# A change to a kernel

A Trainium2 kernel in raw Bass. Each change is traced through the code before it is run; then its result is given, and at the end why.

## The inputs

From the reference program:

~~~python
kernel_name = 'mk_adj_ffn_d1_adj_r2_de0453'
_drawn_inputs = setup_inputs
def setup_inputs(seed: int=0):
    np.random.seed(seed)
    _w = jnp.asarray
    def _rec_inputs():
        import jax
        import jax.numpy as jnp
        _gk = jax.random.key(seed)
        x = -0.000929 + 1 * jax.random.normal(jax.random.fold_in(_gk, 1), (128, 64, 256), jnp.float32)
        _a = jax.random.bernoulli(jax.random.fold_in(_gk, 2), 0.0625, (64, 64))
        adj = _a.astype(jnp.int32)
        return (x, adj)
    x, adj = _rec_inputs()
    def _L0_gnn_setup():
        import jax, jax.numpy as jnp
        import numpy as np
        B, K, DIN, DOUT = (32, 64, 256, 256)
        key = jax.random.key(seed)
        k1, k2, k3, k4 = jax.random.split(key, 4)
        x = jax.random.normal(k1, (B, K, DIN), dtype=jnp.float32)
        adj = jax.random.randint(k2, (K, K), 0, 2, dtype=jnp.int32)
        W = jax.random.normal(k3, (DOUT, 2 * DIN), dtype=jnp.float32) * 0.02
        b = jax.random.normal(k4, (DOUT,), dtype=jnp.float32) * 0.02
        return {'x': x, 'adj': adj, 'W': W, 'b': b}
    _L0_gnn_all = _L0_gnn_setup()
    _L0_gnn_in = {k: v for k, v in _L0_gnn_all.items() if k in ('W', 'b')}
    del _L0_gnn_all
    def _L0_ffn_setup():
        import jax, jax.numpy as jnp
        import numpy as np
        NUM_EXPERTS = 8
        TOP_K = 2
        key = jax.random.key(seed)
        ks = jax.random.split(key, 5)
        B, N, E, H, X = (8, 1024, 256, 384, NUM_EXPERTS)
        s_in = 0.02
        return {'x': jax.random.normal(ks[0], (B, N, E), dtype=jnp.float32), 'Wg': jax.random.normal(ks[1], (E, X), dtype=jnp.float32) * s_in, 'bg': jnp.zeros((X,), dtype=jnp.float32), 'W1': jax.random.normal(ks[2], (X, E, H), dtype=jnp.float32) * (1.0 / np.sqrt(E)), 'b1': jnp.zeros((X, H), dtype=jnp.float32), 'W2': jax.random.normal(ks[3], (X, H, E), dtype=jnp.float32) * (1.0 / np.sqrt(H)), 'b2': jnp.zeros((X, E), dtype=jnp.float32)}
    _L0_ffn_all = _L0_ffn_setup()
    _L0_ffn_in = {k: v for k, v in _L0_ffn_all.items() if k in ('Wg', 'bg', 'W1', 'b1', 'W2', 'b2')}
    del _L0_ffn_all
    return {'x': x, 'adj': adj, 'L0_gnn_W': _L0_gnn_in['W'], 'L0_gnn_b': _L0_gnn_in['b'], 'L0_ffn_Wg': _L0_ffn_in['Wg'], 'L0_ffn_bg': _L0_ffn_in['bg'], 'L0_ffn_W1': _L0_ffn_in['W1'], 'L0_ffn_b1': _L0_ffn_in['b1'], 'L0_ffn_W2': _L0_ffn_in['W2'], 'L0_ffn_b2': _L0_ffn_in['b2']}
def setup_inputs(seed=0):
    import zlib
    import numpy as np
    out = dict(_drawn_inputs(seed))
    spreads = {'L0_ffn_bg': (0.0, 0.1), 'L0_ffn_b1': (0.0, 0.324), 'L0_ffn_b2': (0.0, 0.1)}
    factors = {}
    for name, (base, spread) in spreads.items():
        noise = np.random.default_rng([zlib.crc32(name.encode()), seed]).standard_normal(out[name].shape)
        drawn = base * np.exp(spread * noise) if base else spread * noise
        out[name] = jnp.asarray(drawn.astype(out[name].dtype))
    for name, factor in factors.items():
        out[name] = (out[name] * factor).astype(out[name].dtype)
    return out
~~~

## The kernel

This version passes the check below. Parts that the changes do not touch are left out, as marked.

~~~python
def build(nc, x, adj, adj_t, gnn_wt, gnn_b, wg, bg, w1, b1_t, w2, b2, consts_f, consts_h, out):
    from contextlib import ExitStack
    import concourse.bass as bass
    from concourse import mybir
    F32, F16, BF16 = mybir.dt.float32, mybir.dt.float16, mybir.dt.bfloat16
    I32, U32 = mybir.dt.int32, mybir.dt.uint32
    ALU = mybir.AluOpType
    ACT = mybir.ActivationFunctionType
    AX_X = mybir.AxisListType.X
    ds = bass.ds
    P = 128
    B, NODES, D = x.shape
    TOKENS = B * NODES
    TILES = TOKENS // P
    EXPERTS, _, H = w1.shape
    GROUP = 4
    GROUPS = TILES // GROUP
    DC, HC = D // P, H // P
    EPS = 1e-5
    X_SCALE = 256.0
    W_SCALE = 1024.0
    H_SCALE = 64.0
    BLOCK = 256
    HALVES = BLOCK // P
    LIST_ROWS = TOKENS + BLOCK
    BLOCKS = 2 * TOKENS // BLOCK + EXPERTS
    ZERO_LIST = EXPERTS * LIST_ROWS
    ROWS = ZERO_LIST + BLOCK
    ROW32 = D + EXPERTS
    ROW16 = 2 * ROW32
    NOWHERE = 1 << 20
    RING = 4 * GROUP
    WCOLS = DC * H
    WRING = 4
    col = 0
    cols = {}
    for name, n in (("ident", P), ("iota", 2 * GROUP * EXPERTS), ("list_start", GROUP * EXPERTS),
                    ("token", TILES), ("mask", 3), ("mask3", 1), ("block_row", BLOCKS), ("block", BLOCKS),
# ... lines 39 to 41 left out
    NCF = col
    lists = nc.dram_tensor("lists", [ROWS, ROW32], I32).ap()
    lists16 = lists.bitcast(F16)
    parts = nc.dram_tensor("parts", [2 * TOKENS, D], F32).ap()
    with ExitStack() as ctx:
        def sb(name, shape, dt):
            return ctx.enter_context(nc.sbuf_tensor(name, shape, dt))
        def sem(name):
            return ctx.enter_context(nc.semaphore(name))
        bank = [ctx.enter_context(nc.psum_tensor(f"bank{i}", [P, 512], F32)) for i in range(8)]
# ... lines 52 to 57 left out
        X = sb("X", [P, TILES * D], F32)
        cf = sb("cf", [P, NCF], F32)
        ch = sb("ch", [P, 2 * P], F16)
        def const(name):
            a, n = cols[name]
            return cf[:, a:a + n]
# ... lines 64 to 82 left out
        mv1 = sb("mv1", [P, GROUP * 2], F32)
        mv2 = sb("mv2", [P, GROUP * 2], F32)
        sd1 = sb("sd1", [P, GROUP], F32)
        sd2 = sb("sd2", [P, GROUP], F32)
        rs1 = sb("rs1", [P, TILES], F32)
        nm1 = sb("nm1", [P, TILES], F32)
        rs2 = sb("rs2", [P, TILES], F32)
        nm2 = sb("nm2", [P, TILES], F32)
        xf1 = sb("xf1", [P, 2 * D], F32)
        xn1 = sb("xn1", [P, 2 * 2 * D], F16)
        z = sb("z", [P, 2 * 2 * D], F32)
        xf2 = sb("xf2", [P, 2 * D], F32)
        row = sb("row", [P, RING * ROW32], I32)
# ... lines 96 to 104 left out
        before = sb("before", [P, EXPERTS], F16)
# ... lines 106 to 110 left out
        w_in = sb("w_in", [P, WRING * WCOLS], F32)
        w_sc = sb("w_sc", [P, WCOLS], F32)
        cuts = sb("cuts", [P, 4 * EXPERTS * WCOLS], F16)
        w1h, w1l, w2h, w2l = (cuts[:, i * EXPERTS * WCOLS:(i + 1) * EXPERTS * WCOLS] for i in range(4))
# ... lines 115 to 132 left out
        HCOLS = 2 * HC * BLOCK
# ... lines 134 to 137 left out
        CR = 4
# ... lines 139 to 152 left out
        s_x = sem("s_x")
        s_bn1 = sem("s_bn1")
        s_mv1 = sem("s_mv1")
        s_sd1 = sem("s_sd1")
        s_rs1 = sem("s_rs1")
        s_nm1 = sem("s_nm1")
        s_bn2 = sem("s_bn2")
        s_mv2 = sem("s_mv2")
        s_sd2 = sem("s_sd2")
        s_rs2 = sem("s_rs2")
        s_nm2 = sem("s_nm2")
        s_hi1 = sem("s_hi1")
        s_lo1 = sem("s_lo1")
        s_nbp = sem("s_nbp")
        s_z = sem("s_z")
        s_gnn = sem("s_gnn")
        s_x1 = sem("s_x1")
# ... lines 170 to 181 left out
        s_w = [sem(f"s_w{k}") for k in range(WRING)]
        s_wsc = sem("s_wsc")
        s_wh = sem("s_wh")
# ... lines 185 to 207 left out
        x_dram = x.rearrange("b k d -> (b k) d").rearrange("(t p) d -> p t d", p=P)
        out_dram = out.rearrange("b k d -> (b k) d").rearrange("(t p) d -> p t d", p=P)
        X3 = X[:, :].rearrange("p (t d) -> p t d", d=D)
        N_CONST = 11
        def in_loop(s):
            return not isinstance(s, int)
        def has(s, g):
            return in_loop(s) or 0 <= g < GROUPS
        def has_tile(s, t):
            return in_loop(s) or 0 <= t < TILES
        def wait(eng, semaphore, value):
            if not isinstance(value, int) or value > 0:
                eng.wait_ge(semaphore, value)
        def apart(eng, s):
            if in_loop(s):
                eng.sem_inc(s_apart, 1)
        def ring(g):
            return (g % (RING // GROUP)) * GROUP
        block = ctx.enter_context(nc.Block())
        @block.sync
        def _(sp):
            sp.dma_start(X3[:, 0:GROUP, :], x_dram[:, 0:GROUP, :]).then_inc(s_x, 16)
            sp.wait_ge(s_adjz, 1)
            sp.dma_start(adjt_i[0:NODES, 0:NODES], adj_t).then_inc(s_adj, 16)
            sp.dma_start(adjt_i[NODES:P, NODES:P], adj_t).then_inc(s_adj, 16)
            sp.dma_start(adj_i[0:NODES, :], adj).then_inc(s_adj, 16)
            sp.dma_start(adj_i[NODES:P, :], adj).then_inc(s_adj, 16)
            for g in range(1, 4):
                sp.wait_ge(s_x, 16 * g)
                sp.dma_start(X3[:, g * GROUP:(g + 1) * GROUP, :],
                             x_dram[:, g * GROUP:(g + 1) * GROUP, :]).then_inc(s_x, 16)
            def transposes(g):
                for j in range(GROUP):
                    t = g * GROUP + j
                    sp.wait_ge(s_lo2, t + 1)
                    apart(sp, g)
                    wait(sp, s_sp, t - GROUP + 1)
                    apart(sp, g)
                    sp.dma_start_transpose(
                        gT[:, j * 2 * D:(j + 1) * 2 * D].rearrange("p (c t) -> p c t", t=P),
                        row16[:, ds((ring(g) + j) * ROW16, 2 * D)]).then_inc(s_gT[j], 16)
            def load_and_transpose(g):
                sp.wait_ge(s_x, (g + 4) * 16)
                sp.dma_start(X3[:, ds((g + 4) * GROUP, GROUP), :],
                             x_dram[:, ds((g + 4) * GROUP, GROUP), :]).then_inc(s_x, 16)
                transposes(g)
            load_and_transpose(0)
            with sp.Fori(1, GROUPS - 4) as g:
                load_and_transpose(g)
            with sp.Fori(GROUPS - 4, GROUPS) as g:
                transposes(g)
            sp.wait_ge(s_zeros, 1)
            sp.wait_ge(s_tables, 1)
# ... lines 261 to 269 left out
            def load_rows(b, k):
                r = sp.value_load(start[0:1, ds(b, 1)], min_val=0, max_val=ROWS - BLOCK)
                wait(sp, s_hp, HC * (b - 1))
                sp.dma_start_transpose(
                    xT[:, k * 2 * DC * BLOCK:(k + 1) * 2 * DC * BLOCK]
                    .rearrange("p (c t) -> p c t", t=BLOCK),
                    lists16[ds(r, BLOCK), 0:2 * D]).then_inc(s_xT[k], 16)
            def load_dest(b, k, n):
                r = sp.value_load(start[0:1, ds(b, 1)], min_val=0, max_val=ROWS - BLOCK)
                e = sp.value_load(owner[0:1, ds(b, 1)], min_val=0, max_val=EXPERTS - 1)
                wait(sp, s_part[k], 16 * HALVES * n)
                sp.dma_start(dest[:, k * HALVES:(k + 1) * HALVES],
                             lists[ds(r, BLOCK), ds(e + D, 1)].rearrange("(h p) c -> p (h c)", p=P),
                             allow_slow_non_contiguous=True).then_inc(s_dest[k], 16)
# ... lines 284 to 299 left out
            def part_load(g, k):
                wait(sp, s_sum, (g - CR + 1) * GROUP)
                a = k * 2 * GROUP * D
                for r in range(2):
                    sp.dma_start(pt[:, a + r * GROUP * D:a + (r + 1) * GROUP * D]
                                 .rearrange("p (t d) -> p t d", d=D),
                                 ranks[:, r, ds(g * GROUP, GROUP), :]).then_inc(s_pt[k], 16)
# ... lines 307 to 312 left out
        def _(pool):
# ... lines 314 to 319 left out
            def w_load(k):
                e, which = k % EXPERTS, k // EXPERTS
                src = (w1_dram, w2_dram)[which][:, e]
                a = (k % WRING) * WCOLS
                pool.dma_start(w_in[:, a:a + WCOLS].rearrange("p (c h) -> p c h", h=src.shape[2]),
                               src).then_inc(s_w[k % WRING], 16)
# ... lines 326 to 329 left out
            nc.gpsimd.tensor_copy(bpart[:, 0:D], bb[:, :]).then_inc(s_bias, 1)
            pool.wait_ge(s_bias, 1)
            nc.gpsimd.tensor_tensor(brest[:, 0:D], bb[:, :], bpart[:, 0:D], ALU.subtract).then_inc(s_bias, 1)
            pool.wait_ge(s_bias, 2)
            nc.gpsimd.tensor_copy(bpart[:, D:2 * D], brest[:, 0:D]).then_inc(s_bias, 1)
            pool.wait_ge(s_bias, 3)
            nc.gpsimd.tensor_tensor(brest[:, D:2 * D], brest[:, 0:D], bpart[:, D:2 * D],
                                    ALU.subtract).then_inc(s_bias, 1)
            pool.wait_ge(s_bias, 4)
            nc.gpsimd.tensor_copy(bpart[:, 2 * D:3 * D], brest[:, D:2 * D]).then_inc(s_bias, 1)
            pool.wait_ge(s_bias, 5)
            nc.gpsimd.tensor_scalar(bmask[:, 0:D], bpart[:, 0:D], m[:, 0:1], 1.0, ALU.mult, ALU.mult)
            nc.gpsimd.tensor_scalar(bmask[:, D:2 * D], bpart[:, D:2 * D], m[:, 1:2], 1.0,
                                    ALU.mult, ALU.mult).then_inc(s_bias, 1)
            pool.wait_ge(s_bias, 6)
            nc.gpsimd.tensor_tensor(bmask[:, 0:D], bmask[:, 0:D], bmask[:, D:2 * D], ALU.add).then_inc(s_bias, 1)
            pool.wait_ge(s_bias, 7)
            nc.gpsimd.tensor_scalar(bmask[:, D:2 * D], bpart[:, 2 * D:3 * D], m[:, 2:3], 1.0,
                                    ALU.mult, ALU.mult).then_inc(s_bias, 1)
            pool.wait_ge(s_bias, 8)
            nc.gpsimd.tensor_tensor(bias_rows[:, :], bmask[:, 0:D], bmask[:, D:2 * D], ALU.add).then_inc(s_bias, 1)
            for k in range(2 * EXPERTS):
                e, which = k % EXPERTS, k // EXPERTS
                a = (k % WRING) * WCOLS
                hi = (w1h, w2h)[which][:, e * WCOLS:(e + 1) * WCOLS]
                lo = (w1l, w2l)[which][:, e * WCOLS:(e + 1) * WCOLS]
                pool.wait_ge(s_w[k % WRING], 16 * (k // WRING + 1))
                wait(pool, s_wl, k)
                nc.gpsimd.tensor_scalar(w_sc[:, :], w_in[:, a:a + WCOLS], W_SCALE, 1.0,
                                        ALU.mult, ALU.mult).then_inc(s_wsc, 1)
                pool.wait_ge(s_wsc, k + 1)
                if k + WRING < 2 * EXPERTS:
                    w_load(k + WRING)
                nc.gpsimd.tensor_copy(hi, w_sc[:, :]).then_inc(s_wh, 1)
                pool.wait_ge(s_wh, k + 1)
                nc.gpsimd.tensor_tensor(lo, w_sc[:, :], hi, ALU.subtract).then_inc(s_wl, 1)
            def scatters(g, k):
                pool.wait_ge(s_place, g + 1)
                apart(pool, g)
                for j in range(GROUP):
                    slot = k * GROUP + j
                    for r in range(2):
                        pool.indirect_dma_start(
                            out=lists,
                            out_offset=bass.IndirectOffsetOnAxis(
                                ap=place[:, 2 * slot + r:2 * slot + r + 1], axis=0),
                            in_=row[:, slot * ROW32:(slot + 1) * ROW32], in_offset=None,
                        ).then_inc(s_scat[k], 16)
            NR = RING // GROUP
            PER = 16 * 2 * GROUP
            def scattered(n, k):
                pool.wait_ge(s_scat[k], PER * (n + 1))
                pool.sem_inc(s_free, 1)
            scatters(0, 0)
# ... lines 384 to 386 left out
            with pool.Fori(1, GROUPS // NR) as n:
                scatters(n * NR, 0)
                scattered(n - 1, NR - 1)
                for k in range(1, NR):
                    scatters(n * NR + k, k)
                    scattered(n, k - 1)
            pool.wait_ge(s_scat[NR - 1], PER * (GROUPS // NR))
            pool.sem_inc(s_listed, 1)
            def part_scatter(b, k, n):
# ... lines 396 to 410 left out
        def _(act):
# ... lines 412 to 423 left out
            act.wait_ge(s_const, 16 * N_CONST)
            def step(s, j):
                tau = GROUP * s + j
                if j == 3 and has(s, s + 1):
                    g = s + 1
                    act.wait_ge(s_mv1, GROUP * (g + 1))
                    nc.scalar.activation(sd1[:, :], mv1[:, 1:2 * GROUP:2], ACT.Sqrt,
                                         bias=const("eps"), scale=1.0 / X_SCALE ** 2).then_inc(s_sd1, 1)
                if j == 2 and has(s, s - 1):
                    g = s - 1
                    act.wait_ge(s_mv2, GROUP * (g + 1))
                    nc.scalar.activation(sd2[:, :], mv2[:, 1:2 * GROUP:2], ACT.Sqrt,
                                         bias=const("eps"), scale=1.0 / X_SCALE ** 2).then_inc(s_sd2, 1)
                if has_tile(s, tau):
                    k = j % 2
                    src = X[:, ds(tau * D, D)]
                    act.wait_ge(s_nm1, s + 1)
                    wait(act, s_lo1, tau - 1)
                    wait(act, s_nbp, tau - 1)
                    nc.scalar.activation(xf1[:, k * D:(k + 1) * D], src, ACT.Identity,
                                         bias=nm1[:, ds(tau, 1)], scale=rs1[:, ds(tau, 1)])
                    nc.scalar.activation(xn1[:, k * 2 * D:k * 2 * D + D], src, ACT.Identity,
                                         bias=nm1[:, ds(tau, 1)], scale=rs1[:, ds(tau, 1)]).then_inc(s_hi1, 1)
                if has_tile(s, tau - 1):
                    k = (j + 1) % 2
                    act.wait_ge(s_nbp, tau)
                    wait(act, s_gnn, tau - 2)
                    nc.scalar.activation(z[:, k * 2 * D:(k + 1) * 2 * D], ps_nb[k][:, :], ACT.Copy,
                                         scale=1.0 / X_SCALE).then_inc(s_z, 1)
                if has_tile(s, tau - 7):
                    t = tau - 7
                    g, jj = (s - 2, j + 1) if j < 3 else (s - 1, 0)
                    k = (j + 1) % 2
                    src = X[:, ds(t * D, D)]
                    act.wait_ge(s_nm2, g + 1)
                    wait(act, s_lo2, t - 1)
                    wait(act, s_free, g - RING // GROUP + 1)
                    nc.scalar.activation(xf2[:, k * D:(k + 1) * D], src, ACT.Identity,
                                         bias=nm2[:, ds(t, 1)], scale=rs2[:, ds(t, 1)])
                    nc.scalar.activation(row16[:, ds((ring(g) + jj) * ROW16, D)], src, ACT.Identity,
                                         bias=nm2[:, ds(t, 1)], scale=rs2[:, ds(t, 1)]).then_inc(s_hi2, 1)
            for s in range(-1, 6):
                for j in range(GROUP):
                    step(s, j)
            with act.Fori(6, GROUPS - 1) as s:
                for j in range(GROUP):
                    step(s, j)
            for s in range(GROUPS - 1, GROUPS + 2):
                for j in range(GROUP):
                    step(s, j)
            def gelus(b, k):
                e = act.value_load(owner[0:1, ds(b, 1)], min_val=0, max_val=EXPERTS - 1)
                for c in range(HC):
                    act.wait_ge(s_hp, HC * b + c + 1)
                    wait(act, s_hl, HC * (b - 2) + c + 1)
                    a = (k * HC + c) * BLOCK
                    nc.scalar.activation(hf[:, a:a + BLOCK], ps_h[k][c][:, 0:BLOCK], ACT.Gelu,
                                         bias=b1s[:, ds(e * HC + c, 1)],
                                         scale=1.0 / (X_SCALE * W_SCALE)).then_inc(s_gelu, 1)
            act.wait_ge(s_tables, 2)
            gelus(0, 0)
# ... lines 485 to 489 left out
            with act.Fori(0, GROUPS) as g:
                act.wait_ge(s_sum, GROUP * (g + 1))
                act.dma_start(out_dram[:, ds(g * GROUP, GROUP), :],
                              X3[:, ds(g * GROUP, GROUP), :]).then_inc(s_out, 16)
            act.wait_ge(s_out, 16 * GROUPS)
        @block.tensor
        def _(pe):
            mm = nc.tensor.matmul
            pe.wait_ge(s_const, 16 * N_CONST)
            pe.wait_ge(s_nb, 1)
            mm(ps_place[:, 0:P], ones, nb[:, 0:P], start=True, stop=True).then_inc(s_degp, 1)
            pe.wait_ge(s_deg, 1)
            pe.wait_ge(s_nb, 2)
            pe.wait_ge(s_bias, 9)
            pe.wait_ge(s_wgr, 1)
            def step(s, j):
                tau = GROUP * s + j
                if has_tile(s, tau):
                    k = j % 2
                    pe.wait_ge(s_lo1, tau + 1)
                    wait(pe, s_z, tau - 1)
                    for c in range(DC):
                        for part in range(2):
                            a = k * 2 * D + part * D + c * P
                            last = mm(ps_nb[k][:, c * 2 * P:(c + 1) * 2 * P], xn1[:, a:a + P], nb[:, :],
                                      start=part == 0, stop=part == 1)
                    last.then_inc(s_nbp, 1)
                if has_tile(s, tau - 1):
                    k = (j + 1) % 2
                    o = ps_gnn[k][:, 0:D]
                    pe.wait_ge(s_z, tau)
                    wait(pe, s_x1, tau - 2)
                    mm(o, deg_rows[:, :], bias_rows[:, :], start=True, stop=False)
                    for c in range(DC):
                        a = k * 2 * D + c * 2 * P
                        mm(o, z[:, a:a + P], gw[:, (DC + c) * D:(DC + c + 1) * D], start=False, stop=False)
                        last = mm(o, z[:, a + P:a + 2 * P], gw[:, c * D:(c + 1) * D],
                                  start=False, stop=c == DC - 1)
                    last.then_inc(s_gnn, 1)
                if j == 0 and has(s, s - 4):
                    g = s - 4
                    pe.wait_ge(s_chose, g + 1)
                    n = EXPERTS
                    mm(ps_place[:, 0:GROUP * n], below, chose[:, :], start=True, stop=False)
                    for i in range(GROUP):
                        mm(ps_place[:, i * n:(i + 1) * n], ones, before[:, :], start=False, stop=False)
                        for q in range(i):
                            last = mm(ps_place[:, i * n:(i + 1) * n], ones, chose[:, q * n:(q + 1) * n],
                                      start=False, stop=(i, q) == (GROUP - 1, GROUP - 2))
                    last.then_inc(s_pp, 1)
                if has_tile(s, tau - 11):
                    t = tau - 11
                    g, jj = (s - 3, j + 1) if j < 3 else (s - 2, 0)
                    pe.wait_ge(s_gT[jj], 16 * (g + 1))
                    wait(pe, s_score, g)
                    o = ps_score[:, jj * EXPERTS:(jj + 1) * EXPERTS]
                    for c in range(DC):
                        hi = gT[:, jj * 2 * D + c * P:jj * 2 * D + (c + 1) * P]
                        lo = gT[:, jj * 2 * D + D + c * P:jj * 2 * D + D + (c + 1) * P]
                        wh = wg_h[:, c * EXPERTS:(c + 1) * EXPERTS]
                        wl = wg_h[:, (DC + c) * EXPERTS:(DC + c + 1) * EXPERTS]
                        mm(o, hi, wl, start=c == 0, stop=False)
                        mm(o, lo, wh, start=False, stop=False)
                        last = mm(o, hi, wh, start=False, stop=c == DC - 1)
                    last.then_inc(s_sp, 1)
# ... lines 555 to 560 left out
            for s in range(GROUPS, GROUPS + 4):
                for j in range(GROUP):
                    step(s, j)
            pe.wait_ge(s_place, GROUPS)
            mm(ps_place[:, 0:EXPERTS], ones, before[:, :], start=True, stop=True).then_inc(s_cntp, 1)
            def hidden(b, k, n):
                w0 = pe.value_load(weights_at[0:1, ds(b, 1)], min_val=0, max_val=(EXPERTS - 1) * WCOLS)
                pe.wait_ge(s_xT[k], 16 * (n + 1))
                for h in range(HC):
                    wait(pe, s_gelu, HC * (b - 2) + h + 1)
                    o = ps_h[k][h][:, 0:BLOCK]
                    for c in range(DC):
# ... lines 573 to 609 left out
        def _(dve):
# ... lines 611 to 614 left out
            v.tensor_copy(adj_f[:, :], adj_i[:, :]).then_inc(s_setup, 1)
            v.tensor_scalar(wg_s[:, :], wg_f[:, :], W_SCALE, None, ALU.mult).then_inc(s_setup, 1)
            v.memset(before[:, :], 0.0)
            dve.wait_ge(s_setup, 1)
            v.tensor_reduce(deg[:, :], adj_f[:, :], AX_X, ALU.add).then_inc(s_setup, 1)
            NW = DC * EXPERTS
            dve.wait_ge(s_setup, 2)
            v.tensor_copy(wg_h[:, 0:NW], wg_s[:, :]).then_inc(s_setup, 1)
            dve.wait_ge(s_setup, 3)
            v.tensor_scalar(nb[:, P:2 * P], const("ident"), deg[:, 0:1], None, ALU.mult).then_inc(s_nb, 1)
            dve.wait_ge(s_setup, 4)
            v.tensor_tensor(wg_h[:, NW:2 * NW], wg_s[:, :], wg_h[:, 0:NW], ALU.subtract).then_inc(s_wgr, 1)
            dve.wait_ge(s_degp, 1)
            v.tensor_scalar(deg_rows[:, :], ps_place[:, 0:P], const("mask3"), None, ALU.mult).then_inc(s_deg, 1)
            def step(s, j):
                tau = GROUP * s + j
                if j == 3 and has(s, s - 3):
                    g = s - 3
                    dve.wait_ge(s_sp, GROUP * (g + 1))
                    v.scalar_tensor_tensor(
                        out=score[:, :], in0=ps_score[:, 0:GROUP * EXPERTS],
                        scalar=1.0 / (X_SCALE * W_SCALE), in1=bg4[:, :],
                        op0=ALU.mult, op1=ALU.add).then_inc(s_score, 1)
                if has_tile(s, tau):
                    k = j % 2
                    dve.wait_ge(s_hi1, tau + 1)
                    v.tensor_tensor(xn1[:, k * 2 * D + D:(k + 1) * 2 * D], xf1[:, k * D:(k + 1) * D],
                                    xn1[:, k * 2 * D:k * 2 * D + D], ALU.subtract).then_inc(s_lo1, 1)
                if has_tile(s, tau - 2):
                    k = j % 2
                    xt = X[:, ds((tau - 2) * D, D)]
                    dve.wait_ge(s_gnn, tau - 1)
                    v.tensor_tensor(xt, ps_gnn[k][:, 0:D], xt, ALU.add).then_inc(s_x1, 1)
                if j == 3 and has(s, s + 1):
                    g = s + 1
                    dve.wait_ge(s_sd1, g + 1)
                    v.reciprocal(rs1[:, ds(g * GROUP, GROUP)], sd1[:, :]).then_inc(s_rs1, 1)
                if j == 2 and has(s, s - 1):
                    g = s - 1
                    dve.wait_ge(s_sd2, g + 1)
                    v.reciprocal(rs2[:, ds(g * GROUP, GROUP)], sd2[:, :]).then_inc(s_rs2, 1)
                if has_tile(s, tau + 5):
                    g, jj = (s + 1, j + 1) if j < 3 else (s + 2, 0)
                    dve.wait_ge(s_x, 16 * (g + 1))
                    v.bn_stats(stat1[:, (jj % 2) * 6:(jj % 2) * 6 + 6],
                               X[:, ds((tau + 5) * D, D)]).then_inc(s_bn1, 1)
                if j == 3 and has(s, s + 1):
                    g = s + 1
                    dve.wait_ge(s_rs1, g + 1)
                    v.scalar_tensor_tensor(
                        out=nm1[:, ds(g * GROUP, GROUP)], in0=mv1[:, 0:2 * GROUP:2], scalar=-1.0,
                        in1=rs1[:, ds(g * GROUP, GROUP)], op0=ALU.mult, op1=ALU.mult).then_inc(s_nm1, 1)
                if has_tile(s, tau - 2):
                    jj = (j + 2) % 4
                    dve.wait_ge(s_x1, tau - 1)
                    apart(dve, s)
                    v.bn_stats(stat2[:, (jj % 2) * 6:(jj % 2) * 6 + 6],
                               X[:, ds((tau - 2) * D, D)]).then_inc(s_bn2, 1)
                if j == 2 and has(s, s - 1):
                    g = s - 1
                    dve.wait_ge(s_rs2, g + 1)
                    v.scalar_tensor_tensor(
                        out=nm2[:, ds(g * GROUP, GROUP)], in0=mv2[:, 0:2 * GROUP:2], scalar=-1.0,
                        in1=rs2[:, ds(g * GROUP, GROUP)], op0=ALU.mult, op1=ALU.mult).then_inc(s_nm2, 1)
                if has_tile(s, tau + 5):
                    jj = (j + 1) % 4
                    if j == 3:
                        wait(dve, s_nm1, s + 2)
                    dve.wait_ge(s_bn1, tau + 6)
                    apart(dve, s)
                    v.bn_aggr(mv1[:, 2 * jj:2 * jj + 2], stat1[:, (jj % 2) * 6:(jj % 2) * 6 + 6]).then_inc(s_mv1, 1)
                if has_tile(s, tau - 8):
                    t = tau - 8
                    g, jj = s - 2, j
                    k = j % 2
                    a = (ring(g) + jj) * ROW16
                    dve.wait_ge(s_hi2, t + 1)
                    v.tensor_tensor(row16[:, ds(a + D, D)], xf2[:, k * D:(k + 1) * D],
                                    row16[:, ds(a, D)], ALU.subtract).then_inc(s_lo2, 1)
                if has_tile(s, tau - 2):
                    jj = (j + 2) % 4
                    if j == 2:
                        wait(dve, s_nm2, s)
                    dve.wait_ge(s_bn2, tau - 1)
                    apart(dve, s)
                    v.bn_aggr(mv2[:, 2 * jj:2 * jj + 2], stat2[:, (jj % 2) * 6:(jj % 2) * 6 + 6]).then_inc(s_mv2, 1)
                if j == 3 and has(s, s - 3):
                    choose(s - 3)
                if j == 1 and has(s, s - 4):
                    find_places(s - 4)
            def choose(g):
                n = EXPERTS
                dve.wait_ge(s_score, g + 1)
                apart(dve, g)
                for i in range(GROUP):
                    last = v.max(best[:, 8 * i:8 * i + 8], score[:, n * i:n * (i + 1)])
                last.then_inc(s_route, 1)
                dve.wait_ge(s_route, 5 * g + 1)
                apart(dve, g)
                for i in range(GROUP):
                    last = v.max_index(best_i[:, 8 * i:8 * i + 8], best[:, 8 * i:8 * i + 8],
                                       score[:, n * i:n * (i + 1)])
                last.then_inc(s_route, 1)
                b3 = best[:, :].rearrange("p (t k) -> p t k", k=8)
                v.tensor_tensor(gap[:, ds(g * GROUP, GROUP)], b3[:, :, 1], b3[:, :, 0], ALU.subtract)
                dve.wait_ge(s_route, 5 * g + 2)
                v.tensor_copy(best_f[:, :].rearrange("p (t r) -> p t r", r=2),
                              best_i[:, :].rearrange("p (t k) -> p t k", k=8)[:, :, 0:2]).then_inc(s_route, 1)
                dve.wait_ge(s_route, 5 * g + 3)
                v.tensor_tensor(chose2[:, :].rearrange("p (q e) -> p q e", e=n),
                                const("iota").rearrange("p (q e) -> p q e", e=n),
                                best_f[:, :].unsqueeze(2).to_broadcast([P, 2 * GROUP, n]),
                                ALU.is_equal).then_inc(s_route, 1)
                dve.wait_ge(s_route, 5 * g + 4)
                c4 = chose2[:, :].rearrange("p (t r e) -> p t r e", r=2, e=n)
                v.tensor_tensor(chose[:, :].rearrange("p (t e) -> p t e", e=n),
                                c4[:, :, 0, :], c4[:, :, 1, :], ALU.add).then_inc(s_chose, 1)
                v.scalar_tensor_tensor(
                    out=row[:, ds(ring(g) * ROW32, GROUP * ROW32)]
                    .rearrange("p (t c) -> p t c", c=ROW32)[:, :, D:ROW32],
                    in0=c4[:, :, 1, :], scalar=float(TOKENS),
                    in1=const_token(g).unsqueeze(2).to_broadcast([P, GROUP, n]),
                    op0=ALU.mult, op1=ALU.add)
                dve.wait_ge(s_chose, g + 1)
                v.tensor_reduce(chose_g[:, :], chose[:, :].rearrange("p (t e) -> p e t", e=n),
                                AX_X, ALU.add).then_inc(s_route, 1)
            def const_token(g):
                a, _ = cols["token"]
                return cf[:, ds(g * GROUP + a, GROUP)]
            def find_places(g):
                n = EXPERTS
                dve.wait_ge(s_pp, g + 1)
                v.tensor_tensor(place_e[:, :], ps_place[:, 0:GROUP * n], const("list_start"),
                                ALU.add).then_inc(s_step, 1)
                dve.wait_ge(s_route, 5 * g + 5)
                v.tensor_tensor(before[:, :], before[:, :], chose_g[:, :], ALU.add)
                dve.wait_ge(s_step, 3 * g + 1)
                v.tensor_tensor(place2[:, :].rearrange("p (t r e) -> p t r e", r=2, e=n),
                                chose2[:, :].rearrange("p (t r e) -> p t r e", r=2, e=n),
                                place_e[:, :].rearrange("p (t e) -> p t e", e=n).unsqueeze(2)
                                .to_broadcast([P, GROUP, 2, n]), ALU.mult).then_inc(s_step, 1)
                dve.wait_ge(s_step, 3 * g + 2)
                v.tensor_reduce(place_f[:, :], place2[:, :].rearrange("p (q e) -> p q e", e=n), AX_X,
                                ALU.add).then_inc(s_step, 1)
                dve.wait_ge(s_step, 3 * g + 3)
                v.tensor_copy(place[:, ds(2 * ring(g), 2 * GROUP)], place_f[:, :]).then_inc(s_place, 1)
            for s in range(-2, 4):
                for j in range(GROUP):
                    step(s, j)
            with dve.Fori(4, GROUPS - 2) as s:
                for j in range(GROUP):
                    step(s, j)
            for s in range(GROUPS - 2, GROUPS + 4):
# ... lines 768 to 772 left out
            dve.wait_ge(s_tab, 1)
            v.tensor_tensor(list_end[:, :], count[:, :], const("list_start")[:, 0:n], ALU.add).then_inc(s_tables, 1)
            v.tensor_tensor(full[:, :].rearrange("p (e k) -> p e k", k=most),
                            count[:, :].unsqueeze(2).to_broadcast([P, n, most]),
                            const("whole").rearrange("p (e k) -> p e k", k=most), ALU.is_gt).then_inc(s_tab, 1)
            dve.wait_ge(s_tab, 2)
            v.tensor_reduce(nblk[:, :], full[:, :].rearrange("p (e k) -> p e k", k=most), AX_X,
                            ALU.add).then_inc(s_tab, 1)
            dve.wait_ge(s_tab, 3)
            v.tensor_tensor_scan(cum[:, :], nblk[:, :], const("zero"), 0.0, ALU.add, ALU.add).then_inc(s_tab, 1)
            v.tensor_scalar(skip[:, :], nblk[:, :], -float(BLOCK), float(LIST_ROWS), ALU.mult,
                            ALU.add).then_inc(s_tab, 1)
# ... lines 785 to 790 left out
            v.tensor_tensor(skipped[:, :].rearrange("p (b e) -> p b e", e=n), p3,
                            skip[:, :].unsqueeze(1).to_broadcast([P, BLOCKS, n]), ALU.mult).then_inc(s_tab, 1)
            v.tensor_reduce(owner_f[:, :], p3, AX_X, ALU.add).then_inc(s_tab, 1)
            dve.wait_ge(s_tab, 7)
# ... lines 795 to 862 left out
def host_constants(tokens, experts, group, block):
# ... lines 864 to 868 left out
    def rows(a):
        return np.broadcast_to(np.asarray(a, np.float32).reshape(1, -1), (p, np.size(a)))
    parts = [
        np.eye(p, dtype=np.float32),
        rows(np.tile(np.arange(experts), 2 * group)),
        rows(np.tile(np.arange(experts) * list_rows, group)),
# ... lines 875 to 879 left out
        rows(np.tile(np.arange(tokens // block) * block, experts)),
# ... lines 881 to 886 left out
def kernel(x, adj, L0_gnn_W, L0_gnn_b, L0_ffn_Wg, L0_ffn_bg, L0_ffn_W1, L0_ffn_b1, L0_ffn_W2, L0_ffn_b2):
# ... lines 888 to 906 left out
    args = {k: nc.dram_tensor(f"in_{k}", a.shape, mybir.dt.from_np(a.dtype), kind="ExternalInput").ap()
            for k, a in arrays.items()}
    out = nc.dram_tensor("out_x", x.shape, mybir.dt.float32, kind="ExternalOutput").ap()
# ... lines 910 to 913 left out
~~~

## The check

Each version is built for the chip and then run in the instruction-level simulator with its race detector on. The run must end, and the outputs must be finite and agree with the reference within bounds. A version can fail by a data race, a semaphore race, a deadlock, NaN or inf, wrong values, a read of memory that it has not written, or a refusal by the build. The simulator fills memory that was never written with NaN and refuses most reads of bytes that still belong to an earlier tile. The race detector takes semaphore waits and drains, with what follows from them, as order. Queue order serves between TensorE's matmuls and transposes, except in the row-tile case below; on another engine it does not order a compute instruction's write after an earlier compute instruction's read, whatever the distance. It also counts as data races, when nothing orders them, two engines on one PSUM bank and 32-partition quadrant, reads included; two matmuls from different row tiles of one tiling mode into one bank and quadrant; and two Pool instructions in which different Q7 cores both read or both write the same 16 partitions, the cores being counted from each operand's start partition. A wait on an engine's compute instruction covers its earlier compute instructions. Most reads of SBUF or PSUM bytes last written under another tensor's name are refused, padding included.

## Change 1, to the kernel above

~~~diff
--- before.py
+++ after.py
@@ -32,6 +32,7 @@
     RING = 4 * GROUP
     WCOLS = DC * H
     WRING = 4
+    AHEAD = 7
     col = 0
     cols = {}
     for name, n in (("ident", P), ("iota", 2 * GROUP * EXPERTS), ("list_start", GROUP * EXPERTS),
@@ -88,8 +89,10 @@
         nm1 = sb("nm1", [P, TILES], F32)
         rs2 = sb("rs2", [P, TILES], F32)
         nm2 = sb("nm2", [P, TILES], F32)
-        xf1 = sb("xf1", [P, 2 * D], F32)
-        xn1 = sb("xn1", [P, 2 * 2 * D], F16)
+        mvc1 = sb("mvc1", [P, GROUP * 2], F32)
+        mvc2 = sb("mvc2", [P, GROUP * 2], F32)
+        xf1 = sb("xf1", [P, GROUP * D], F32)
+        xn1 = sb("xn1", [P, GROUP * 2 * D], F16)
         z = sb("z", [P, 2 * 2 * D], F32)
         xf2 = sb("xf2", [P, 2 * D], F32)
         row = sb("row", [P, RING * ROW32], I32)
@@ -153,6 +156,8 @@
         s_x = sem("s_x")
         s_bn1 = sem("s_bn1")
         s_mv1 = sem("s_mv1")
+        s_mvc1 = sem("s_mvc1")
+        s_mvc2 = sem("s_mvc2")
         s_sd1 = sem("s_sd1")
         s_rs1 = sem("s_rs1")
         s_nm1 = sem("s_nm1")
@@ -232,7 +237,7 @@
             sp.dma_start(adjt_i[NODES:P, NODES:P], adj_t).then_inc(s_adj, 16)
             sp.dma_start(adj_i[0:NODES, :], adj).then_inc(s_adj, 16)
             sp.dma_start(adj_i[NODES:P, :], adj).then_inc(s_adj, 16)
-            for g in range(1, 4):
+            for g in range(1, AHEAD):
                 sp.wait_ge(s_x, 16 * g)
                 sp.dma_start(X3[:, g * GROUP:(g + 1) * GROUP, :],
                              x_dram[:, g * GROUP:(g + 1) * GROUP, :]).then_inc(s_x, 16)
@@ -247,14 +252,14 @@
                         gT[:, j * 2 * D:(j + 1) * 2 * D].rearrange("p (c t) -> p c t", t=P),
                         row16[:, ds((ring(g) + j) * ROW16, 2 * D)]).then_inc(s_gT[j], 16)
             def load_and_transpose(g):
-                sp.wait_ge(s_x, (g + 4) * 16)
-                sp.dma_start(X3[:, ds((g + 4) * GROUP, GROUP), :],
-                             x_dram[:, ds((g + 4) * GROUP, GROUP), :]).then_inc(s_x, 16)
+                sp.wait_ge(s_x, (g + AHEAD) * 16)
+                sp.dma_start(X3[:, ds((g + AHEAD) * GROUP, GROUP), :],
+                             x_dram[:, ds((g + AHEAD) * GROUP, GROUP), :]).then_inc(s_x, 16)
                 transposes(g)
             load_and_transpose(0)
-            with sp.Fori(1, GROUPS - 4) as g:
+            with sp.Fori(1, GROUPS - AHEAD) as g:
                 load_and_transpose(g)
-            with sp.Fori(GROUPS - 4, GROUPS) as g:
+            with sp.Fori(GROUPS - AHEAD, GROUPS) as g:
                 transposes(g)
             sp.wait_ge(s_zeros, 1)
             sp.wait_ge(s_tables, 1)
@@ -358,10 +363,9 @@
                 nc.gpsimd.tensor_scalar(w_sc[:, :], w_in[:, a:a + WCOLS], W_SCALE, 1.0,
                                         ALU.mult, ALU.mult).then_inc(s_wsc, 1)
                 pool.wait_ge(s_wsc, k + 1)
+                pool.wait_ge(s_wh, k + 1)
                 if k + WRING < 2 * EXPERTS:
                     w_load(k + WRING)
-                nc.gpsimd.tensor_copy(hi, w_sc[:, :]).then_inc(s_wh, 1)
-                pool.wait_ge(s_wh, k + 1)
                 nc.gpsimd.tensor_tensor(lo, w_sc[:, :], hi, ALU.subtract).then_inc(s_wl, 1)
             def scatters(g, k):
                 pool.wait_ge(s_place, g + 1)
@@ -424,35 +428,25 @@
             act.wait_ge(s_const, 16 * N_CONST)
             def step(s, j):
                 tau = GROUP * s + j
-                if j == 3 and has(s, s + 1):
-                    g = s + 1
-                    act.wait_ge(s_mv1, GROUP * (g + 1))
-                    nc.scalar.activation(sd1[:, :], mv1[:, 1:2 * GROUP:2], ACT.Sqrt,
-                                         bias=const("eps"), scale=1.0 / X_SCALE ** 2).then_inc(s_sd1, 1)
-                if j == 2 and has(s, s - 1):
-                    g = s - 1
-                    act.wait_ge(s_mv2, GROUP * (g + 1))
-                    nc.scalar.activation(sd2[:, :], mv2[:, 1:2 * GROUP:2], ACT.Sqrt,
-                                         bias=const("eps"), scale=1.0 / X_SCALE ** 2).then_inc(s_sd2, 1)
                 if has_tile(s, tau):
-                    k = j % 2
+                    k = j
                     src = X[:, ds(tau * D, D)]
                     act.wait_ge(s_nm1, s + 1)
-                    wait(act, s_lo1, tau - 1)
-                    wait(act, s_nbp, tau - 1)
+                    wait(act, s_lo1, tau - 3)
+                    wait(act, s_nbp, tau - 3)
                     nc.scalar.activation(xf1[:, k * D:(k + 1) * D], src, ACT.Identity,
                                          bias=nm1[:, ds(tau, 1)], scale=rs1[:, ds(tau, 1)])
                     nc.scalar.activation(xn1[:, k * 2 * D:k * 2 * D + D], src, ACT.Identity,
                                          bias=nm1[:, ds(tau, 1)], scale=rs1[:, ds(tau, 1)]).then_inc(s_hi1, 1)
-                if has_tile(s, tau - 1):
-                    k = (j + 1) % 2
-                    act.wait_ge(s_nbp, tau)
-                    wait(act, s_gnn, tau - 2)
+                if has_tile(s, tau - 2):
+                    k = j % 2
+                    act.wait_ge(s_nbp, tau - 1)
+                    wait(act, s_gnn, tau - 3)
                     nc.scalar.activation(z[:, k * 2 * D:(k + 1) * 2 * D], ps_nb[k][:, :], ACT.Copy,
                                          scale=1.0 / X_SCALE).then_inc(s_z, 1)
-                if has_tile(s, tau - 7):
-                    t = tau - 7
-                    g, jj = (s - 2, j + 1) if j < 3 else (s - 1, 0)
+                if has_tile(s, tau - 9):
+                    t = tau - 9
+                    g, jj = (s - 2, j - 1) if j > 0 else (s - 3, 3)
                     k = (j + 1) % 2
                     src = X[:, ds(t * D, D)]
                     act.wait_ge(s_nm2, g + 1)
@@ -462,13 +456,23 @@
                                          bias=nm2[:, ds(t, 1)], scale=rs2[:, ds(t, 1)])
                     nc.scalar.activation(row16[:, ds((ring(g) + jj) * ROW16, D)], src, ACT.Identity,
                                          bias=nm2[:, ds(t, 1)], scale=rs2[:, ds(t, 1)]).then_inc(s_hi2, 1)
-            for s in range(-1, 6):
+                if j == 1 and has(s, s + 1):
+                    g = s + 1
+                    act.wait_ge(s_mvc1, g + 1)
+                    nc.scalar.activation(sd1[:, :], mvc1[:, 1:2 * GROUP:2], ACT.Sqrt,
+                                         bias=const("eps"), scale=1.0 / X_SCALE ** 2).then_inc(s_sd1, 1)
+                if j == 3 and has(s, s - 1):
+                    g = s - 1
+                    act.wait_ge(s_mvc2, g + 1)
+                    nc.scalar.activation(sd2[:, :], mvc2[:, 1:2 * GROUP:2], ACT.Sqrt,
+                                         bias=const("eps"), scale=1.0 / X_SCALE ** 2).then_inc(s_sd2, 1)
+            for s in range(-1, 7):
                 for j in range(GROUP):
                     step(s, j)
-            with act.Fori(6, GROUPS - 1) as s:
+            with act.Fori(7, GROUPS - 1) as s:
                 for j in range(GROUP):
                     step(s, j)
-            for s in range(GROUPS - 1, GROUPS + 2):
+            for s in range(GROUPS - 1, GROUPS + 3):
                 for j in range(GROUP):
                     step(s, j)
             def gelus(b, k):
@@ -504,21 +508,21 @@
             pe.wait_ge(s_wgr, 1)
             def step(s, j):
                 tau = GROUP * s + j
-                if has_tile(s, tau):
-                    k = j % 2
-                    pe.wait_ge(s_lo1, tau + 1)
-                    wait(pe, s_z, tau - 1)
+                if has_tile(s, tau - 1):
+                    k, slot = (j + 1) % 2, (j + 3) % 4
+                    pe.wait_ge(s_lo1, tau)
+                    wait(pe, s_z, tau - 2)
                     for c in range(DC):
                         for part in range(2):
-                            a = k * 2 * D + part * D + c * P
+                            a = slot * 2 * D + part * D + c * P
                             last = mm(ps_nb[k][:, c * 2 * P:(c + 1) * 2 * P], xn1[:, a:a + P], nb[:, :],
                                       start=part == 0, stop=part == 1)
                     last.then_inc(s_nbp, 1)
-                if has_tile(s, tau - 1):
-                    k = (j + 1) % 2
+                if has_tile(s, tau - 2):
+                    k = j % 2
                     o = ps_gnn[k][:, 0:D]
-                    pe.wait_ge(s_z, tau)
-                    wait(pe, s_x1, tau - 2)
+                    pe.wait_ge(s_z, tau - 1)
+                    wait(pe, s_x1, tau - 3)
                     mm(o, deg_rows[:, :], bias_rows[:, :], start=True, stop=False)
                     for c in range(DC):
                         a = k * 2 * D + c * 2 * P
@@ -526,7 +530,7 @@
                         last = mm(o, z[:, a + P:a + 2 * P], gw[:, c * D:(c + 1) * D],
                                   start=False, stop=c == DC - 1)
                     last.then_inc(s_gnn, 1)
-                if j == 0 and has(s, s - 4):
+                if j == 2 and has(s, s - 4):
                     g = s - 4
                     pe.wait_ge(s_chose, g + 1)
                     n = EXPERTS
@@ -537,9 +541,8 @@
                             last = mm(ps_place[:, i * n:(i + 1) * n], ones, chose[:, q * n:(q + 1) * n],
                                       start=False, stop=(i, q) == (GROUP - 1, GROUP - 2))
                     last.then_inc(s_pp, 1)
-                if has_tile(s, tau - 11):
-                    t = tau - 11
-                    g, jj = (s - 3, j + 1) if j < 3 else (s - 2, 0)
+                if has_tile(s, tau - 12):
+                    g, jj = s - 3, j
                     pe.wait_ge(s_gT[jj], 16 * (g + 1))
                     wait(pe, s_score, g)
                     o = ps_score[:, jj * EXPERTS:(jj + 1) * EXPERTS]
@@ -626,81 +629,98 @@
             v.tensor_tensor(wg_h[:, NW:2 * NW], wg_s[:, :], wg_h[:, 0:NW], ALU.subtract).then_inc(s_wgr, 1)
             dve.wait_ge(s_degp, 1)
             v.tensor_scalar(deg_rows[:, :], ps_place[:, 0:P], const("mask3"), None, ALU.mult).then_inc(s_deg, 1)
+            def cut_weights(k):
+                e, which = k % EXPERTS, k // EXPERTS
+                a = (k % WRING) * WCOLS
+                dve.wait_ge(s_w[k % WRING], 16 * (k // WRING + 1))
+                v.tensor_scalar((w1h, w2h)[which][:, e * WCOLS:(e + 1) * WCOLS], w_in[:, a:a + WCOLS],
+                                W_SCALE, None, ALU.mult).then_inc(s_wh, 1)
             def step(s, j):
                 tau = GROUP * s + j
-                if j == 3 and has(s, s - 3):
-                    g = s - 3
+                if j == 0 and has(s, s - 4):
+                    g = s - 4
                     dve.wait_ge(s_sp, GROUP * (g + 1))
                     v.scalar_tensor_tensor(
                         out=score[:, :], in0=ps_score[:, 0:GROUP * EXPERTS],
                         scalar=1.0 / (X_SCALE * W_SCALE), in1=bg4[:, :],
                         op0=ALU.mult, op1=ALU.add).then_inc(s_score, 1)
-                if has_tile(s, tau):
-                    k = j % 2
-                    dve.wait_ge(s_hi1, tau + 1)
+                if has_tile(s, tau - 1):
+                    k = (j + 3) % 4
+                    dve.wait_ge(s_hi1, tau)
                     v.tensor_tensor(xn1[:, k * 2 * D + D:(k + 1) * 2 * D], xf1[:, k * D:(k + 1) * D],
                                     xn1[:, k * 2 * D:k * 2 * D + D], ALU.subtract).then_inc(s_lo1, 1)
-                if has_tile(s, tau - 2):
-                    k = j % 2
-                    xt = X[:, ds((tau - 2) * D, D)]
-                    dve.wait_ge(s_gnn, tau - 1)
+                if has_tile(s, tau - 3):
+                    k = (j + 1) % 2
+                    xt = X[:, ds((tau - 3) * D, D)]
+                    dve.wait_ge(s_gnn, tau - 2)
                     v.tensor_tensor(xt, ps_gnn[k][:, 0:D], xt, ALU.add).then_inc(s_x1, 1)
-                if j == 3 and has(s, s + 1):
+                if j == 2 and has(s, s + 1):
                     g = s + 1
                     dve.wait_ge(s_sd1, g + 1)
                     v.reciprocal(rs1[:, ds(g * GROUP, GROUP)], sd1[:, :]).then_inc(s_rs1, 1)
-                if j == 2 and has(s, s - 1):
-                    g = s - 1
+                if j == 0 and has(s, s - 2):
+                    g = s - 2
                     dve.wait_ge(s_sd2, g + 1)
                     v.reciprocal(rs2[:, ds(g * GROUP, GROUP)], sd2[:, :]).then_inc(s_rs2, 1)
-                if has_tile(s, tau + 5):
-                    g, jj = (s + 1, j + 1) if j < 3 else (s + 2, 0)
-                    dve.wait_ge(s_x, 16 * (g + 1))
+                if has_tile(s, tau + 7):
+                    g, jj = (s + 2, j - 1) if j > 0 else (s + 1, 3)
+                    if jj == 0 or not in_loop(s):
+                        dve.wait_ge(s_x, 16 * (g + 1))
                     v.bn_stats(stat1[:, (jj % 2) * 6:(jj % 2) * 6 + 6],
-                               X[:, ds((tau + 5) * D, D)]).then_inc(s_bn1, 1)
-                if j == 3 and has(s, s + 1):
+                               X[:, ds((tau + 7) * D, D)]).then_inc(s_bn1, 1)
+                if j == 2 and has(s, s + 1):
                     g = s + 1
                     dve.wait_ge(s_rs1, g + 1)
                     v.scalar_tensor_tensor(
-                        out=nm1[:, ds(g * GROUP, GROUP)], in0=mv1[:, 0:2 * GROUP:2], scalar=-1.0,
+                        out=nm1[:, ds(g * GROUP, GROUP)], in0=mvc1[:, 0:2 * GROUP:2], scalar=-1.0,
                         in1=rs1[:, ds(g * GROUP, GROUP)], op0=ALU.mult, op1=ALU.mult).then_inc(s_nm1, 1)
-                if has_tile(s, tau - 2):
-                    jj = (j + 2) % 4
-                    dve.wait_ge(s_x1, tau - 1)
+                if has_tile(s, tau - 3):
+                    jj = (j + 1) % 4
+                    dve.wait_ge(s_x1, tau - 2)
                     apart(dve, s)
                     v.bn_stats(stat2[:, (jj % 2) * 6:(jj % 2) * 6 + 6],
-                               X[:, ds((tau - 2) * D, D)]).then_inc(s_bn2, 1)
-                if j == 2 and has(s, s - 1):
-                    g = s - 1
+                               X[:, ds((tau - 3) * D, D)]).then_inc(s_bn2, 1)
+                if j == 0 and has(s, s - 2):
+                    g = s - 2
                     dve.wait_ge(s_rs2, g + 1)
                     v.scalar_tensor_tensor(
-                        out=nm2[:, ds(g * GROUP, GROUP)], in0=mv2[:, 0:2 * GROUP:2], scalar=-1.0,
+                        out=nm2[:, ds(g * GROUP, GROUP)], in0=mvc2[:, 0:2 * GROUP:2], scalar=-1.0,
                         in1=rs2[:, ds(g * GROUP, GROUP)], op0=ALU.mult, op1=ALU.mult).then_inc(s_nm2, 1)
-                if has_tile(s, tau + 5):
-                    jj = (j + 1) % 4
-                    if j == 3:
-                        wait(dve, s_nm1, s + 2)
-                    dve.wait_ge(s_bn1, tau + 6)
+                if has_tile(s, tau + 7):
+                    jj = (j + 3) % 4
+                    if j == 1:
+                        wait(dve, s_mvc1, s + 2)
+                    dve.wait_ge(s_bn1, tau + 8)
                     apart(dve, s)
                     v.bn_aggr(mv1[:, 2 * jj:2 * jj + 2], stat1[:, (jj % 2) * 6:(jj % 2) * 6 + 6]).then_inc(s_mv1, 1)
-                if has_tile(s, tau - 8):
-                    t = tau - 8
-                    g, jj = s - 2, j
+                if has_tile(s, tau - 10):
+                    t = tau - 10
+                    g, jj = (s - 2, j - 2) if j > 1 else (s - 3, j + 2)
                     k = j % 2
                     a = (ring(g) + jj) * ROW16
                     dve.wait_ge(s_hi2, t + 1)
                     v.tensor_tensor(row16[:, ds(a + D, D)], xf2[:, k * D:(k + 1) * D],
                                     row16[:, ds(a, D)], ALU.subtract).then_inc(s_lo2, 1)
-                if has_tile(s, tau - 2):
-                    jj = (j + 2) % 4
-                    if j == 2:
-                        wait(dve, s_nm2, s)
-                    dve.wait_ge(s_bn2, tau - 1)
+                if has_tile(s, tau - 3):
+                    jj = (j + 1) % 4
+                    if j == 3:
+                        wait(dve, s_mvc2, s)
+                    dve.wait_ge(s_bn2, tau - 2)
                     apart(dve, s)
                     v.bn_aggr(mv2[:, 2 * jj:2 * jj + 2], stat2[:, (jj % 2) * 6:(jj % 2) * 6 + 6]).then_inc(s_mv2, 1)
-                if j == 3 and has(s, s - 3):
-                    choose(s - 3)
-                if j == 1 and has(s, s - 4):
+                if j == 0 and has(s, s + 1):
+                    g = s + 1
+                    wait(dve, s_nm1, g)
+                    dve.wait_ge(s_mv1, GROUP * (g + 1))
+                    v.tensor_copy(mvc1[:, :], mv1[:, :]).then_inc(s_mvc1, 1)
+                if j == 2 and has(s, s - 1):
+                    g = s - 1
+                    wait(dve, s_nm2, g)
+                    dve.wait_ge(s_mv2, GROUP * (g + 1))
+                    v.tensor_copy(mvc2[:, :], mv2[:, :]).then_inc(s_mvc2, 1)
+                if j == 0 and has(s, s - 4):
+                    choose(s - 4)
+                if j == 3 and has(s, s - 4):
                     find_places(s - 4)
             def choose(g):
                 n = EXPERTS
@@ -758,9 +778,13 @@
                                 ALU.add).then_inc(s_step, 1)
                 dve.wait_ge(s_step, 3 * g + 3)
                 v.tensor_copy(place[:, ds(2 * ring(g), 2 * GROUP)], place_f[:, :]).then_inc(s_place, 1)
+            k = 0
             for s in range(-2, 4):
                 for j in range(GROUP):
                     step(s, j)
+                    if s >= -1 and k < 2 * EXPERTS:
+                        cut_weights(k)
+                        k += 1
             with dve.Fori(4, GROUPS - 2) as s:
                 for j in range(GROUP):
                     step(s, j)
~~~

### Trace

1. Hunks in order.
- `AHEAD = 7`.
- New `mvc1`, `mvc2` of [P, 8] F32. `xf1` and `xn1` grow from 2 to 4 slots.
- New semaphores `s_mvc1`, `s_mvc2`.
- SP loads X seven groups ahead, with new loop bounds.
- Pool no longer writes `hi`. It waits on `s_wh` before `w_load`.
- ACT: slots, lags (tau-2 for z, tau-9 for xf2), the Sqrts moved to the end of a step and reading the copies, new loop ranges.
- PE: neighbour product on tau-1, gnn on tau-2, place at j == 2, score on tau-12.
- DVE: `cut_weights`, new lags, two `tensor_copy` into `mvc1`/`mvc2`, `choose` at j == 0 and `find_places` at j == 3.

2. X loads. TILES is 64 and GROUPS is 16. The prologue loads groups 0 to 6, each behind the one before. `load_and_transpose(0)` waits for 112 = 7*16 and loads group 7. The loop 1..8 loads 8..15, and 9..15 only transpose. The chain of waits keeps one X load in flight, so `s_x` is unambiguous.

3. Does a skipped `s_x` wait expose an X read? In the loop, `if jj == 0 or not in_loop(s)` waits at j = 1 for group s+2. Steps j = 2, 3 and the next j = 0 (g = s+1, jj = 3) read that same group. Loop entry s = 4, j = 0 reads group 5, waited at s = 3, j = 1. The last loop trip, s = 13, j = 3, reads tile 62. Tile 63 falls at s = 14, j = 0, outside the loop, where it is waited. This is closed.

4. Weights. `cut_weights(k)` is called from s = -1, so 20 calls are available and 16 are used. DVE waits `s_w[k % 4]` for 16*(k//4+1), reads `w_in` and writes `hi` in F16. Pool reads the same slot into `w_sc`, waits `s_wsc` and `s_wh` at k+1, then reloads the slot. Both readers have therefore finished before the new DMA, and neither wait on `s_w` can see the next load's increments. Pool's `lo` subtract reads `hi` after `s_wh`. `w_sc` is reused only after `wait(pool, s_wl, k)`. `s_wh` is now incremented by DVE alone in the printed lines. The removed Pool copy takes only its own increment with it.

5. Can DVE and Pool block each other there? Cut k+4 needs load k+4, which needs cut k and Pool's own read. The first four loads sit in or near left-out lines (326 to 329 among them); the waits there are not judged. The loop itself has no cycle. The `k` inside `step` is local and does not disturb the outer counter.

6. Four-slot `xn1`/`xf1`. ACT writes tile tau into slot j after `s_lo1 >= tau-3` and `s_nbp >= tau-3`, which cover tile tau-4, the slot's last user. At tau = 4 both values are 1. DVE uses slot (j+3)%4 for tile tau-1 behind `s_hi1 >= tau`. PE uses the same slot behind `s_lo1 >= tau`. The indices agree.

7. z and PSUM. Tile tau-1 goes to `ps_nb[(j+1)%2]` behind `s_z >= tau-2`, which covers tile tau-3. ACT reads tile tau-2 from `ps_nb[j%2]` behind `s_nbp >= tau-1`, and overwrites z behind `s_gnn >= tau-3`, covering tile tau-4. PE's gnn waits `s_x1 >= tau-3`, so DVE has read tile tau-4 from that `ps_gnn`. DVE then reads tile tau-3 from `ps_gnn[(j+1)%2]`. Parities agree, and these accesses are waited by bank. The bank assignment is in left-out lines 52 to 57.

8. Is `mvc1` overwritten early? The copy of group g at (g-1, 0) waits `s_nm1 >= g` and `s_mv1 >= 4(g+1)`. The earlier nm1 has waited `s_rs1`, which waited `s_sd1`, so both ACT's and DVE's earlier reads are finished. `mv1` is rewritten at j = 1 for group s+2 behind `s_mvc1 >= s+2`; at s = -1 that is 1, reached one step before. DVE's own read of `mvc1` in nm1 waits on a reciprocal issued after the copy, and a wait on an engine's compute instruction covers its earlier compute instructions. `sd1` is rewritten only after `s_mvc1`, hence after the previous nm1.

9. `mvc2` likewise. The copy at (s, 2) for s-1 follows the aggregate of tile 4s-1 in that same step. Tile 4s's aggregate at (s, 3) waits `s_mvc2 >= s`. nm2 of s-2 runs at (s, 0), before the copy's `s_nm2 >= s-1`.

10. `stat1` and `stat2` alternate by tile. The aggregate of t-1 waits for the statistics of t-1, issued after the aggregate of t-2, so statistics t find their slot free. The counts tau+8 and tau-2 match tiles tau+7 and tau-3.

11. Row and list path. ACT's tile 4s+j-9 gives (s-2, j-1), or (s-3, 3) at j = 0. DVE's 4s+j-10 gives (s-2, j-2), or (s-3, j+2). Both are right. `xf2` parity matches, and its reuse waits `s_lo2 >= t-1`. Group 4 needs `s_free >= 1`, the right count for a ring of four groups. Starting ACT's loop at 7 makes the first in-loop value 1.

12. `choose(g)` and `find_places(g)` are now in one s. PE's place at (s, 2) waits `s_chose`, issued after `find_places(g-1)` read `ps_place`. `find_places` waits `s_pp` before changing `before`; it also waits `s_route >= 5g+5` and `s_step >= 3g+2`, which cover DVE's own reads, and the next `choose` comes after these waits, so `chose` and `chose2` are free. Score at (s, 0) waits all four `s_sp`; PE's tiles of the next group wait `s_score`.

13. Deadlock by steps. ACT at step n needs DVE and PE only from steps before n. DVE needs ACT and PE from before n. PE needs ACT and DVE up to n. Pool frees group s-6 after issuing s-5, whose places come at (s-1, 3), before ACT asks at (s, 1). SP loads group s+2 after transposes(s-6), whose lo2 tiles are long done. No cycle appears.

14. Tails. ACT's tile 63 falls at tau = 72, s = 18, included by `GROUPS + 3`. DVE's lo2 falls at 73, PE's score at 75, and `choose(15)` and `find_places(15)` at s = 19, the last trip. PE's middle loop is left out (555 to 560).

15. Operands and space. `tensor_copy` and an F16 `tensor_scalar` on DVE in SBUF are legal, and the copies are written before their first reads. Growth is about 4.2 KiB per partition. The total cannot be formed from the printed lines.

16. Forecast: no fault is met. The riskiest new access is DVE reading `w_in` while Pool reloads the slot, closed by `pool.wait_ge(s_wh, k + 1)` before `w_load`. The remaining doubt is unseen space and left-out lines. The version should pass.

Verdict before the run: it passes the check (chance of passing: 86 in 100).

### Result

The version passed the check.

## Why change 1 passed

A near version deadlocked:

~~~text
DeadlockException: Deadlock detected!
simulate(): machine quiescent with 9 timeline(s) still parked — deadlock:
  Core 0: DVE waits for SP, SP waits for DVE.
  The program has branches, so an instruction said to be still to come may never run.
  Core 0: DVE is stuck at I-3894 (BNStats, kernel.py:668): s_x (Sem109) is 80 and must be >= 96. SP I-96 (DMACopy, kernel.py:255) would add 16, but comes 5 instructions after I-73, where SP is stuck.
  Core 0: SP is stuck at I-73 (DmaTransposeAnt, kernel.py:250): s_lo2 (Sem129) is 3 and must be >= 4. DVE I-3901 (TensorTensor, kernel.py:701) would add 1, but comes 4 instructions after I-3894, where DVE is stuck; 24 more instructions would add to it.
[cut]
~~~

From that version to this one:

~~~diff
--- before.py
+++ after.py
@@ -33,4 +33,5 @@
     WCOLS = DC * H
     WRING = 4
+    AHEAD = 7
     col = 0
     cols = {}
@@ -237,5 +238,5 @@
             sp.dma_start(adj_i[0:NODES, :], adj).then_inc(s_adj, 16)
             sp.dma_start(adj_i[NODES:P, :], adj).then_inc(s_adj, 16)
-            for g in range(1, 4):
+            for g in range(1, AHEAD):
                 sp.wait_ge(s_x, 16 * g)
                 sp.dma_start(X3[:, g * GROUP:(g + 1) * GROUP, :],
@@ -252,12 +253,12 @@
                         row16[:, ds((ring(g) + j) * ROW16, 2 * D)]).then_inc(s_gT[j], 16)
             def load_and_transpose(g):
-                sp.wait_ge(s_x, (g + 4) * 16)
-                sp.dma_start(X3[:, ds((g + 4) * GROUP, GROUP), :],
-                             x_dram[:, ds((g + 4) * GROUP, GROUP), :]).then_inc(s_x, 16)
+                sp.wait_ge(s_x, (g + AHEAD) * 16)
+                sp.dma_start(X3[:, ds((g + AHEAD) * GROUP, GROUP), :],
+                             x_dram[:, ds((g + AHEAD) * GROUP, GROUP), :]).then_inc(s_x, 16)
                 transposes(g)
             load_and_transpose(0)
-            with sp.Fori(1, GROUPS - 4) as g:
+            with sp.Fori(1, GROUPS - AHEAD) as g:
                 load_and_transpose(g)
-            with sp.Fori(GROUPS - 4, GROUPS) as g:
+            with sp.Fori(GROUPS - AHEAD, GROUPS) as g:
                 transposes(g)
             sp.wait_ge(s_zeros, 1)
~~~

The easiest place to break was the depth of the X prefetch. DVE's `bn_stats` now runs seven tiles ahead, so at s = 3, j = 1 it reads tile 20 in group 5 and waits for `s_x` >= 96. Later in that same step DVE writes tile 3's low half and increments `s_lo2` to 4.

In the near version SP loads groups 0 to 3, then group 4 in `load_and_transpose(0)`. That gives 80, the value in the message. Group 5 comes only in the next trip, behind `sp.wait_ge(s_lo2, t + 1)` for t = 3. SP stands with `s_lo2` at 3, needing 4. DVE's increment comes 4 instructions after the stuck `BNStats`, and SP's load comes after the stuck transpose: a cycle.

With `AHEAD = 7` and `for g in range(1, AHEAD):` groups 0 to 6 need no transpose, so `s_x` reaches 112 freely. In general, group g+7 follows the transposes of g-1, whose last `s_lo2` comes at (g+2, 1). DVE needs that group only at (g+5, 1), three groups later. The rule is from the code: a queue stops at its first unmet wait, so the load that a consumer needs must not stand behind that consumer's later output.

On a chip. No chip run of this version is shown, and a pass in the simulator leaves that open.

The trace in hindsight. The forecast was right. Step 13 decided it: "SP loads group s+2 after transposes(s-6), whose lo2 tiles are long done". Recounted, tile 4s-21 has its lo2 at (s-3, 1), three groups before the read at (s, 1). Step 2's counts of 112 and loads 8..15 hold. Step 15's growth figure is false: "about 4.2 KiB"; the growth is 2048 + 2048 + 64 = 4160 bytes, or 4.06 KiB. Step 16 ranked the `w_in` reload as riskiest, although the near run broke on the X prefetch. Steps 5, 7, 14 and 15 left parts open on unprinted lines or an unformed total: first weight loads, bank assignment, PE's middle loop, space. The pass settles them for the check.

To carry over. When a consumer is moved further ahead of a pipeline whose loads share an in-order queue with waits on that pipeline's output, compare the step that needs each load with the step that releases the wait in front of it, and deepen the prefetch until the release comes strictly first.
